# A change to a kernel

A Trainium2 kernel in raw Bass. Each change is traced through the code before it is run; then its result is given, and at the end why.

## The inputs

From the reference program:

~~~python
kernel_name = 'mk_conv_seq_d2_conv_nchw64_4b49e2'
~~~

The reference program's inputs, by name, type and shape:

~~~text
x: float32 [8, 64, 128, 128]
L0_conv_Wq: float32 [64, 64]
L0_conv_bq: float32 [64]
L0_conv_Wk: float32 [64, 64]
L0_conv_bk: float32 [64]
L0_conv_dw0: float32 [64, 1, 5, 1]
L0_conv_bdw0: float32 [64]
L0_conv_pw0: float32 [64, 64]
L0_conv_bpw0: float32 [64]
L0_conv_g0: float32 [64]
L0_conv_be0: float32 [64]
L0_conv_dw1: float32 [64, 1, 1, 5]
L0_conv_bdw1: float32 [64]
L0_conv_pw1: float32 [64, 64]
L0_conv_bpw1: float32 [64]
L0_conv_g1: float32 [64]
L0_conv_be1: float32 [64]
L0_conv_Wh: float32 [64, 128]
L0_conv_bh: float32 [64]
L0_conv_Wo: float32 [64, 64]
L0_conv_bo: float32 [64]
L0_conv_Wp: float32 [64, 64]
L0_conv_bp: float32 [64]
L0_conv_gn: float32 [64]
L0_conv_bn_: float32 [64]
L1_conv_in_proj_w: float32 [256, 64]
L1_conv_conv_w: float32 [128, 4]
L1_conv_conv_b: float32 [128]
L1_conv_x_proj_w: float32 [36, 128]
L1_conv_dt_proj_w: float32 [128, 4]
L1_conv_dt_proj_b: float32 [128]
L1_conv_A_log: float32 [128, 16]
L1_conv_D: float32 [128]
L1_conv_out_proj_w: float32 [64, 128]
L1_conv_proj_w: float32 [64, 64]
L1_conv_proj_b: float32 [64]
L1_conv_ln_g: float32 [64]
L1_conv_ln_b: float32 [64]
~~~

## The kernel

This version passes the check below. Parts that the changes do not touch are left out, as marked.

~~~python
import math
from contextlib import ExitStack
import numpy as np
import concourse.bass as bass
from concourse import mybir
F32 = mybir.dt.float32
BF16 = mybir.dt.bfloat16
ALU = mybir.AluOpType
ACT = mybir.ActivationFunctionType
AX = mybir.AxisListType
LN_EXP = "natural_log_exp_and_others"
P = 128
B, C, H, W = 8, 64, 128, 128
HP, WP = H // 2, W // 2
N = HP * WP
TB = 512
NQ = N // TB
# ... lines 18 to 23 stand in the diff
PADH = HP + 4
D = 128
S = 16
TAPS = 4
EPS = 1e-5
INV_STD = float(1.0 / np.sqrt(1.0 + 1e-5))
TILES = B * H * W // TB
TPI = TILES // B
# ... lines 32 to 34 left out
LAYOUT = [
# ... lines 36 to 40 left out
    ("gn", 128, 64), ("bn", 128, 64), ("gavg", 128, 128), ("eps", 128, 1),
# ... lines 42 to 54 left out
def attention_phase(nc, x, small, rows, zn):
    with ExitStack() as ctx:
# ... lines 57 to 60 left out
        def sem(name):
            return ctx.enter_context(nc.semaphore(name))
# ... lines 63 to 67 left out
        xin = [sb(f"xin{i}", [P, 16, W]) for i in range(2)]
        rowsum = sb("rowsum", [P, 8, W])
        xb = sb("xb", [P, PADH * WP])
        xv = xb[0:64, :].rearrange("p (h w) -> p h w", w=WP)
        xh = xb[64:128, :].rearrange("p (h w) -> p h w", w=WP + 4)
        yc = sb("yc", [P, N])
        yx = sb("yx", [P, TB])
# ... lines 75 to 99 left out
        dwq = sb("dwq", [P, 5])
# ... lines 101 to 115 left out
        pe_passed = sem("a_pe_passed")
        pool_passed = sem("a_pool_passed")
        dve_passed = sem("a_dve_passed")
        zeroed = sem("zeroed")
        x_in = [sem(f"x_in{i}") for i in range(2)]
        rows_added = sem("rows_added")
        pooled = [sem(f"pooled{i}") for i in range(2)]
# ... lines 123 to 128 stand in the diff
        gap_v = sem("gap_v")
        tg_ready = sem("tg_ready")
        qk_mm = sem("qk_mm")
        sig_done = sem("sig_done")
        kb_done = sem("kb_done")
        kf_done = sem("kf_done")
        kh_done = sem("kh_done")
        ka_done = sem("ka_done")
        v_mm = sem("v_mm")
        v_done = sem("v_done")
        gelu_done = sem("gelu_done")
        ph_mm = sem("ph_mm")
# ... lines 141 to 160 left out
        def queries(p, ch, lo=0, hi=P):
# ... lines 162 to 164 left out
        def _(sp):
# ... lines 166 to 169 left out
            for i in range(TAIL // 64):
                o = HEAD + B * N + 64 * i
                sp.dma_start(zn[o:o + 64, :], zeros[0:64, :]).then_inc(pads_out, 16)
            def load_x(b):
                with sp.Fori(0, 4) as c2:
                    for s in range(2):
                        sp.wait_ge(pooled[s], (b * 4 + c2) * 2)
                        for h in range(2):
                            sp.dma_start(xin[s][64 * h:64 * h + 64, :, :].rearrange("p h w -> p (h w)"),
                                         x[b, :, bass.ds((c2 * 2 + s) * 2048, 2048)]).then_inc(x_in[s], 16)
# ... lines 180 to 188 left out
            with sp.Fori(0, B - 2) as b:
# ... lines 190 to 192 left out
            for b in (B - 2, B - 1):
                store_zn(b, range(NQ))
            for s in range(2):
                sp.wait_ge(zn_out[s], 16 * B * NQ // 2)
            sp.wait_ge(pads_out, 16 * (1 + TAIL // 64))
        @block.gpsimd
        def _(pool):
# ... lines 200 to 204 left out
            def pooling(b):
                with pool.Fori(0, 4) as c2:
                    for s in range(2):
                        c = c2 * 2 + s
                        pool.wait_ge(x_in[s], (b * 4 + c2 + 1) * 32)
                        pool.wait_ge(pooled[1 - s], (b * 4 + c2 + s) * 2)
                        pool.tensor_tensor(rowsum[:, :, :], xin[s][:, 0:16:2, :], xin[s][:, 1:16:2, :],
                                           ALU.add).then_inc(rows_added, 1)
                        pool.wait_ge(rows_added, (b * 4 + c2) * 2 + s + 1)
                        pool.tensor_tensor(xv[:, bass.ds(2 + c * 8, 8), :], rowsum[0:64, :, 0:W:2],
# ... lines 215 to 264 stand in the diff
            dve.tensor_scalar(dwq[:, :], w("dw"), 0.25, None, ALU.mult).then_inc(setup_v, 1)
            dve.tensor_scalar(woq[:, 0:C], w("woT"), 0.25, None, ALU.mult).then_inc(setup_v, 1)
            for i in range(2):
                dve.tensor_scalar(sbr[:, i:i + 1], w(f"g{i}"), INV_STD, None, ALU.mult).then_inc(setup_v, 1)
            dve.wait_ge(setup_v, 4)
            for i in range(2):
                dve.tensor_scalar(pws[:, i, :], w(f"pw{i}"), sbr[:, i:i + 1], None, ALU.mult).then_inc(setup_v, 1)
            for i in range(2):
                dve.scalar_tensor_tensor(tbr[:, i, 0:1], w(f"bpw{i}"), sbr[:, i:i + 1], w(f"be{i}"),
                                         ALU.mult, ALU.add).then_inc(setup_v, 1)
            dve.wait_ge(setup_p, 2)
            dve.tensor_scalar(wc[:, :], st[0][:, 0:P], C ** -0.5, None, ALU.mult).then_inc(setup_v, 1)
            dve.tensor_scalar(bqq[:, 0:1], st[1][:, 0:1], w("bh"), C ** -0.5, ALU.add, ALU.mult).then_inc(setup_v, 1)
# ... lines 278 to 281 left out
            dve.tensor_scalar(woq[:, C:2 * C - 1], s1[1][0:64, 0:C - 1], 0.25, None, ALU.mult).then_inc(setup_v, 1)
            dve.tensor_copy(bov[:, C:2 * C - 1], mb[:, 0:C - 1]).then_inc(setup_v, 1)
            def tap(b, ch, k):
                yv = yc[0:64, bass.ds(ch * TB, TB)].rearrange("p (h w) -> p h w", w=WP)
                rows_k = xv[:, bass.ds(ch * 8 + k, 8), :]
                if k == 0:
                    dve.wait_ge(ph_mm, b * NQ)
                    dve.tensor_scalar(yv, rows_k, dwq[0:64, 0:1], None, ALU.mult).then_inc(tap_v, 1)
                else:
                    dve.wait_ge(tap_v, (b * NQ + ch) * 5 + k)
                    dve.scalar_tensor_tensor(yv, rows_k, dwq[0:64, k:k + 1], yv, ALU.mult,
                                             ALU.add).then_inc(tap_v, 1)
# ... lines 294 to 303 left out
            def shift_row(g, par):
                dve.wait_ge(mh_done, g + 1)
                for lo in (32, 96):
                    dve.scalar_tensor_tensor(mneg[par][lo:lo + 32, :], s1[0][lo:lo + 32, :], -1.0,
                                             mneg[par][lo:lo + 32, :], ALU.mult,
                                             ALU.subtract).then_inc(mneg_done, 1)
            def quotients(b, p, j):
# ... lines 311 to 314 left out
                for qb in range(4):
                    vq = vv[p][:, j * 4 + qb, 0:C]
                    dve.scalar_tensor_tensor(z[:, qb, :], zt[:, qb, 0:C], rden[:, qb:qb + 1], vq,
                                             ALU.mult, ALU.add).then_inc(z_step, 1)
# ... lines 319 to 322 left out
            def variances(g):
                dve.wait_ge(z_step, g * 9 + 9)
                dve.sem_inc(dve_passed, 1)
                for qb in range(4):
                    dve.bn_aggr(mv[:, qb, :], stats[:, qb, :]).then_inc(var_done, 1)
            def centred(g):
                dve.wait_ge(rstd_done, g + 1)
                dve.wait_ge(var_done, g * 4 + 4)
                for qb in range(4):
                    dve.tensor_scalar(zn1[:, qb, :], z[:, qb, :], mv[:, qb, 0:1], rstd[:, qb:qb + 1],
                                      ALU.subtract, ALU.mult).then_inc(ln_step, 1)
            def normalised(b, j):
# ... lines 335 to 337 left out
                dve.tensor_tensor(zn2[:, :, :], zn1[:, :, :], w("gn").unsqueeze(1).broadcast_to([P, 4, C]),
                                  ALU.mult).then_inc(ln_step, 1)
                dve.wait_ge(ln_step, g * 5 + 5)
                dve.wait_ge(zn_out[s], (b * (NQ // 2) + j2) * 16)
                dve.tensor_tensor(znb[s][:, :, :], zn2[:, :, :], w("bn").unsqueeze(1).broadcast_to([P, 4, C]),
                                  ALU.add).then_inc(zn_ready[s], 1)
            def mean(b):
                for s in range(2):
                    dve.wait_ge(pooled[s], (b + 1) * 8)
                dve.wait_ge(tg_ready, b * 2 * NQ)
                dve.tensor_reduce(gsum[0:64, :], xv[:, 2:2 + HP, :], AX.XY, ALU.add).then_inc(gap_v, 1)
                dve.wait_ge(gap_v, b * 3 + 1)
                for half in range(2):
                    dve.tensor_scalar(gapf[64 * half:64 * half + 64, :], gsum[0:64, :], 1.0 / (16 * N), None,
                                      ALU.mult).then_inc(gap_v, 1)
            def keys_values(b, p, behind):
                def bias_values(ch):
                    dve.wait_ge(v_mm, b * NQ + ch + 1)
                    dve.tensor_tensor(vv[p][:, ch * 4:ch * 4 + 4, 0:2 * C - 1],
                                      mb[:, 0:4 * (2 * C - 1)].rearrange("p (t c) -> p t c", c=2 * C - 1),
                                      bov[:, :].unsqueeze(1).broadcast_to([P, 4, 2 * C - 1]), ALU.add)\
                       .then_inc(v_done, 1)
                t = S1_EARLY
                if behind is not None:
# ... lines 362 to 364 left out
                if behind is not None:
# ... lines 366 to 368 left out
                if behind is not None:
                    dve.wait_ge(pv_mm, behind * (KT // 2))
                    dve.sem_inc(dve_passed, 1)
                for ch in range(NQ):
                    g = b * NQ + ch
                    cols = slice(ch * TB, ch * TB + TB)
# ... lines 375 to 377 left out
                    dve.scalar_tensor_tensor(kb[:, :], st[2 * (ch % 2) + 1][:, :], w("bk"), sg[ch % 2][:, :],
                                             ALU.add, ALU.mult).then_inc(kb_done, 1)
                    dve.wait_ge(kb_done, g + 1)
                    dve.tensor_tensor(kt[p][:, cols], kb[:, :], kt[p][:, cols], ALU.add).then_inc(kf_done, 1)
                    if behind is not None and t < 32:
# ... lines 383 to 385 left out
                    if behind is not None and t < 32:
                        maximum(behind, t + 1)
                        t += 2
                    if behind is None and ch >= 2:
                        for own in range(4 * (ch - 2), 4 * (ch - 1)):
                            maximum(0, own)
            def chunk(b, p, j, first, more):
# ... lines 393 to 399 left out
                for t in range(32):
# ... lines 401 to 406 left out
                    if t == 11 and before:
                        variances(g - 1)
# ... lines 409 to 412 left out
                    if t > 11 and todo:
                        tap(b + 1, *todo.pop(0))
                if deferred:
                    keys_values(b + 1, 1 - p, g + 1)
                if not last:
                    shift_row(g + 1, (j + 1) % 2)
                if more and j == 1:
                    mean(b + 1)
# ... lines 421 to 430 stand in the diff
            shift_row(0, 0)
            image(0, 0, True, True)
            with dve.Fori(0, (B - 2) // 2) as b2:
                for s in range(2):
                    image(b2 * 2 + s + 1, 1 - s, False, True)
            image(B - 1, 1, False, False)
            quotients(B - 1, 1, NQ - 1)
            moments(B * NQ - 1)
            variances(B * NQ - 1)
            centred(B * NQ - 1)
            normalised(B - 1, NQ - 1)
        @block.scalar
        def _(act):
# ... lines 444 to 450 left out
            def rstds(g):
                act.wait_ge(var_done, g * 4 + 4)
                act.activation(lnv[:, :], mv[:, :, 1], ACT.Ln, bias=w("eps")).then_inc(setup_a, 1)
                act.wait_ge(setup_a, g + 1)
                act.activation(rstd[:, :], lnv[:, :], ACT.Exp, scale=-0.5).then_inc(rstd_done, 1)
            def scaled(p, ch, half):
                cols, rows_c, tops = slice(ch * TB, ch * TB + TB), slice(ch * 8, ch * 8 + 8), slice(ch * 8 + 2, ch * 8 + 10)
                lo = 64 * half
                src = xv[:, tops, :] if half == 0 else xh[:, rows_c, 2:2 + WP]
                act.activation(kt[p][lo:lo + 64, cols].rearrange("p (h w) -> p h w", w=WP), src, ACT.Copy,
                               scale=gapf[lo:lo + 64, :]).then_inc(tg_ready, 1)
            def round_keys(b, p, ch):
                act.wait_ge(kf_done, b * NQ + ch + 1)
# ... lines 464 to 470 stand in the diff
                    act.activation(yc[:, cols], yc[:, cols], ACT.Gelu, bias=w("bdw")).then_inc(gelu_done, 2)
                for ch in range(NQ):
                    g = b * NQ + ch
                    act.wait_ge(qk_mm, g * 2 + 1)
                    act.wait_ge(kb_done, g - 1) if ch > 0 else act.wait_ge(kb_done, g)
                    act.activation(sg[ch % 2][:, :], st[2 * (ch % 2)][:, :], ACT.Sigmoid, bias=w("bq"))\
# ... lines 477 to 481 left out
                    cols = slice(ch * TB, ch * TB + TB)
                    act.wait_ge(ph_mm, g + 1)
                    act.activation(queries(p, ch), ob[:, :], ACT.Identity, bias=bqq[:, 0:1]).then_inc(qf_done, 1)
# ... lines 485 to 513 left out
            def image(b, p, first, more):
                for j in range(NQ):
                    chunk(b, p, j, first, more)
# ... lines 517 to 524 left out
            image(0, 0, True, True)
            with act.Fori(0, (B - 2) // 2) as b2:
                for s in range(2):
                    image(b2 * 2 + s + 1, 1 - s, False, True)
            image(B - 1, 1, False, False)
            outputs(B * NQ - 1)
            rstds(B * NQ - 1)
        @block.tensor
        def _(pe):
# ... lines 534 to 546 left out
            def score_block(g, p, j, t):
                pe.wait_ge(s1_max, g * 32 + t - 1) if t >= 2 else pe.wait_ge(s1_max, g * 32)
                kc, qb = t // 4, t % 4
                q = slice(j * TB + qb * P, j * TB + qb * P + P)
# ... lines 551 to 553 left out
            def rounded(b, t):
                if t % 4 == 0:
                    if t == 0:
                        pe.wait_ge(qm_done, b * NQ + 1)
                    pe.wait_ge(ka_done, b * NQ + t // 4 + 1)
                    pe.sem_inc(pe_passed, 1)
            def max_rows(g):
                pe.wait_ge(mq_done, g + 1)
                for qb in range(4):
                    mm = pe.matmul(s1[0][:, qb * P:qb * P + P], mq[:, qb:qb + 1].broadcast_to([P, P]), w("ident"),
# ... lines 564 to 578 left out
            def keys_queries(b, p, behind, pq):
                def gates(ch):
                    g = b * NQ + ch
                    cols = slice(ch * TB, ch * TB + TB)
                    pe.wait_ge(tg_ready, g * 2 + 2)
                    pe.wait_ge(kb_done, g - 1 if ch > 0 else g)
                    if ch == 0 and behind is not None:
                        pe.wait_ge(exp_done, behind * KT)
                    pe.sem_inc(pe_passed, 1)
# ... lines 588 to 591 left out
                def own_values(ch):
                    pe.wait_ge(v_done, b * NQ + ch)
                    if ch == 0 and behind is not None:
                        pe.wait_ge(z_step, (behind - 1) * 9)
                    pe.sem_inc(pe_passed, 1)
                    for t in range(4):
                        o = 2 * WP + (ch * 4 + t) * P
                        mm = pe.matmul(mb[:, t * (2 * C - 1):(t + 1) * (2 * C - 1)], xb[0:64, o:o + P], woq[:, :],
                                       start=True, stop=True)
                    mm.then_inc(v_mm, 1)
                def own_queries(ch):
                    g = b * NQ + ch
                    pe.wait_ge(gelu_done, g + 1)
                    if ch == 0:
                        if behind is not None:
# ... lines 607 to 609 left out
                    pe.matmul(ob[:, :], wc[:, :], yc[:, ch * TB:ch * TB + TB], start=True,
                              stop=True).then_inc(ph_mm, 1)
                if behind is not None:
# ... lines 613 to 616 left out
                if behind is not None:
# ... lines 618 to 620 left out
                if behind is not None:
# ... lines 622 to 624 left out
                for ch in range(NQ):
                    own_queries(ch)
                    if behind is not None and t < 32:
# ... lines 628 to 630 left out
                    if behind is not None and t < 32:
                        score_block(behind, pq, NQ - 1, t + 1)
                        t += 2
                    if behind is not None and ch == NQ - 2:
# ... lines 635 to 637 left out
                    if behind is None and ch >= 2:
# ... lines 639 to 641 left out
            def chunk(b, p, j, first, more):
# ... lines 643 to 670 left out
                for u in range(KT // 4):
                    if not begun or u >= 1:
                        pe.wait_ge(exp_done, g * KT + 4 * u - 2)
                    pe.sem_inc(pe_passed, 1)
# ... lines 675 to 679 left out
                    pe.sem_inc(pe_passed, 1)
# ... lines 681 to 703 left out
            def image(b, p, first, more):
                for j in range(NQ):
                    chunk(b, p, j, first, more)
# ... lines 707 to 711 left out
            image(0, 0, True, True)
            with pe.Fori(0, (B - 2) // 2) as b2:
                for s in range(2):
                    image(b2 * 2 + s + 1, 1 - s, False, True)
            image(B - 1, 1, False, False)
            weighted(B * NQ - 1, 1, KT - 4)
            weighted(B * NQ - 1, 1, KT - 2)
            project(B * NQ - 1)
# ... lines 720 to 731 left out
def mamba_phase(nc, zn, crow, small, sel, up, out):
    with ExitStack() as ctx:
# ... lines 734 to 737 left out
        def sem(name):
            return ctx.enter_context(nc.semaphore(name))
        skip = AT["gavg"][0] - P
        wt = sb("m_small", [P, NCOL - skip])
        def w(name):
            o, r, c = AT[name]
            return wt[0:r, 0:P] if name == "ident" else wt[0:r, o - skip:o - skip + c]
# ... lines 745 to 773 left out
        sl = sb("sl", [P, TB])
# ... lines 775 to 786 left out
        ubank = psum("ubank")
        vbank = psum("vbank")
        small_in = sem("m_small_in")
        pe_passed = sem("m_pe_passed")
        pool_passed = sem("m_pool_passed")
        ini_v = sem("ini_v")
# ... lines 793 to 803 left out
        v_mm = sem("m_v_mm")
        bc_mm = sem("bc_mm")
        ct_done = sem("ct_done")
# ... lines 807 to 812 left out
        bcs_done = sem("bcs_done")
# ... lines 814 to 821 left out
        dl_done = sem("dl_done")
# ... lines 823 to 834 left out
        var_mm = sem("var_mm")
        lnr_done = sem("lnr_done")
# ... lines 837 to 843 left out
        def _(sp):
# ... lines 845 to 852 left out
            def spread(tau, par, count, first):
                sp.wait_ge(ct_done, tau + 1)
# ... lines 855 to 859 left out
                for k in range(4):
                    sp.dma_start(cc[par][:, 4 * k:4 * k + 4, :].rearrange("p n t -> p (n t)"),
                                 crow[par:par + 1, 4 * k * TB:(4 * k + 4) * TB].broadcast_to([P, 4 * TB]))\
# ... lines 863 to 865 left out
                sp.dma_start(cc[par][:, S:S + NB, :].rearrange("p n t -> p (n t)"),
                             crow[par:par + 1, S * TB:(S + NB) * TB].broadcast_to([P, NB * TB]))\
                  .then_inc(b_in[par], 16)
            sp.sem_inc(out_dma[1], 32)
# ... lines 870 to 875 left out
            with sp.Fori(0, B) as b:
                with sp.Fori(0, PAIRS // 2) as i:
# ... lines 878 to 896 left out
        def _(pool):
            def prep(n, tau, par):
                if n == 7:
                    pool.wait_ge(ev_done, tau + 1)
                    pool.wait_ge(ed_done, tau + 1)
                    pool.wait_ge(l2_done, tau)
                    pool.sem_inc(pool_passed, 1)
                    pool.tensor_tensor(cv[:, :], ed[:, :], ev[:, :], ALU.subtract).then_inc(cv_done, 1)
                if n == 8:
                    pool.wait_ge(cv_done, tau + 1)
                    pool.wait_ge(lv_done, tau + 1)
                    pool.wait_ge(dl_done, tau)
                    pool.tensor_tensor(l2[:, :], lv[:, :], cv[:, :], ALU.subtract).then_inc(l2_done, 1)
                if n == 12:
                    pool.wait_ge(dl_done, tau + 1)
                    pool.wait_ge(xc_done, tau + 1)
                    pool.tensor_tensor(du[par][:, :], dl[par][:, :], xc[par][:, :], ALU.mult).then_inc(du_done, 1)
# ... lines 914 to 916 left out
            def residual(pair, q, k):
# ... lines 918 to 920 left out
                pool.tensor_tensor(ot[q][:, :], so[:, :], ures[q][:, :], ALU.add).then_inc(add_done, 1)
            def inputs(k, g, par, count, first):
# ... lines 923 to 925 left out
                pool.tensor_tensor(dbp[:, k, :], cc[par][:, S + k, :], du[par][:, :], ALU.mult).then_inc(dbp_done, 1)
            def step(n, g, par, count, first):
# ... lines 928 to 935 left out
                pool.tensor_tensor(pr[:, n % 8, :], h[:, n, :], cc[par][:, n, :], ALU.mult).then_inc(prod_done, 1)
            for n in range(K):
                prep(n, 0, 0)
            for n in range(K):
                step(n, 0, 0, 1, True)
                prep(n, 1, 1)
            with pool.Fori(0, B) as b:
                with pool.Fori(0, PAIRS // 2) as i:
                    for u in range(4):
# ... lines 945 to 948 left out
                        for n in range(K):
                            step(n, g + 1, 1 - s, pair + s + 1, False)
                            post(n, s, pair, pp, k)
                            prep(n, g + 2, s)
            residual(TILES // 2, 1, TILES // 4)
        @block.vector
        def _(dve):
            dve.memset(h[:, :, TB - 1:TB], 0.0).then_inc(ini_v, 1)
            dve.memset(pbank[:, :], 0.0).then_inc(ini_v, 1)
            dve.memset(ures[1][:, :], 0.0).then_inc(ini_v, 1)
            dve.wait_ge(small_in, 48)
            dve.tensor_tensor(tapw[:, 0, :], w("inT")[:, 0:P], w("tapA"), ALU.mult).then_inc(ini_v, 1)
            dve.tensor_tensor(tapw[:, 1, :], w("inT")[:, 0:P], w("tapB"), ALU.mult).then_inc(ini_v, 1)
            dve.wait_ge(ini_a, 1)
            dve.tensor_scalar(a[:, :], aexp[:, :], -1.0, None, ALU.mult).then_inc(ini_v, 1)
            dve.wait_ge(ini_p, 3)
            dve.tensor_copy(wdl[:, :], bbank[0][:, 0:P]).then_inc(ini_v, 1)
            dve.tensor_copy(wg[:, :], bbank[1][0:64, 0:64]).then_inc(ini_v, 1)
            dve.tensor_copy(pbc[:, :], bbank[2][:, 0:1]).then_inc(ini_v, 1)
            dve.wait_ge(ini_p, 4)
            dve.tensor_copy(wf[:, :], bbank[3][:, 0:64]).then_inc(ini_v, 1)
            dve.tensor_scalar(neg[:, :], w("ident")[0:64, 0:64], -1.0, None, ALU.mult).then_inc(ini_v, 1)
            dve.tensor_scalar(dskip[:, :], w("ident"), w("Dv"), None, ALU.mult).then_inc(ini_v, 1)
            dve.memset(u2[0][0:64, 0:2], 0.0).then_inc(ini_v, 1)
            dve.memset(u2[0][64:128, 0:3], 0.0).then_inc(ini_v, 1)
            def prep(n, tau, par, first):
                if n == 11:
                    dve.wait_ge(rv_done, tau + 1)
                    dve.wait_ge(l2_done, tau + 1)
                    if not first:
                        dve.wait_ge(da_done, (tau - 2) * S + max(DECAY_AT))
                        dve.wait_ge(du_done, tau - 1)
                    dve.tensor_tensor(dl[par][:, :], l2[:, :], vbank[:, :], ALU.add).then_inc(dl_done, 1)
            def post(n, g, s, pair):
                if n == 3:
# ... lines 984 to 986 left out
                    dve.tensor_tensor(yb[s][:, :], ybank[:, :], sz[s][:, :], ALU.mult).then_inc(yb_done, 1)
            def quotient(pair):
                dve.wait_ge(rs_done, pair + 1)
                dve.wait_ge(add_done, pair)
                dve.scalar_tensor_tensor(qn[:, :], pbank[:, :], pbc[:, :], rs[:, :], ALU.add,
                                         ALU.mult).then_inc(qn_done, 1)
            def inputs(n, g, par):
# ... lines 994 to 998 left out
                dve.tensor_tensor(bbank[n % 4][:, :], bbank[n % 4][:, :], du[par][:, :], ALU.mult)\
                   .then_inc(db_done, 1)
            def step(n, g, par, first):
# ... lines 1002 to 1017 left out
                dve.tensor_tensor_scan(h[:, n, :], decay, inp, h[:, n, TB - 1:TB],
                                       ALU.mult, ALU.add).then_inc(scan_done, 1)
            for n in range(K):
                prep(n, 0, 0, True)
            inputs(0, 0, 0)
            for n in range(K):
                step(n, 0, 0, True)
                prep(n, 1, 1, True)
            with dve.Fori(0, B) as b:
                with dve.Fori(0, PAIRS // 2) as i:
                    for u in range(4):
# ... lines 1029 to 1034 left out
                        for n in range(K):
                            step(n, g + 1, 1 - s, False)
                            post(n, g, s, pair)
                            prep(n, g + 2, s, False)
            quotient(TILES // 2)
        @block.scalar
        def _(act):
            act.wait_ge(small_in, 48)
            act.preload_act_table_set(LN_EXP)
            act.activation(aexp[:, :], w("Alog"), ACT.Exp).then_inc(ini_a, 1)
            act.wait_ge(ini_v, 14)
            def prep(n, tau, par, count, start, first, pair=None):
                if n == -1:
                    if not start:
                        act.wait_ge(u2_done, tau * 2)
                        if not first:
                            act.wait_ge(conv_mm, tau - 1)
                            act.wait_ge(z_mm, tau - 1)
                            act.wait_ge(ures_done, tau - 1)
                        act.copy(u2[par][0:64, 0:2], u2[1 - par][0:64, TB:TB + 2]).then_inc(hist_done, 1)
                        act.copy(u2[par][64:128, 0:3], u2[1 - par][64:128, TB:TB + 3]).then_inc(hist_done, 1)
                    act.wait_ge(u_mm, tau + 1)
                    act.copy(u2[par][0:64, 2:2 + TB], ubank[0:64, :]).then_inc(u2_done, 1)
                    if not start:
                        act.wait_ge(hist_done, tau * 2)
                    act.copy(u2[par][64:128, 3:3 + TB], ubank[64:128, :]).then_inc(u2_done, 1)
                if n == 1:
# ... lines 1062 to 1065 left out
                    act.activation(xc[par][:, :], vbank[:, :], ACT.Silu, bias=w("convb")).then_inc(xc_done, 1)
                    if not start:
# ... lines 1068 to 1070 left out
                        act.activation(sz[1 - par][:, :], ubank[:, :], ACT.Silu).then_inc(sz_done, 1)
                    if pair is not None:
                        finish(pair)
                    act.preload_act_table_set(LN_EXP)
                if n == 4:
                    act.wait_ge(v_mm, tau + 1)
                    act.wait_ge(cv_done, tau)
                    act.activation(av[:, :], vbank[:, :], ACT.Abs, bias=w("dtb")).then_inc(abs_done, 1)
# ... lines 1079 to 1081 left out
                    act.copy(bcs[par][:, :], ubank[0:96, :]).then_inc(hi_done, 1)
# ... lines 1083 to 1086 left out
                    act.copy(ct, ubank[96:96 + S + NB, :]).then_inc(ct_done, 1)
                    act.wait_ge(ev_done, tau + 1)
                    act.wait_ge(dl_done, tau)
                    act.activation(e1[:, :], ev[:, :], ACT.Identity, bias=1.0).then_inc(e1_done, 1)
                    act.wait_ge(l2_done, tau)
                    act.wait_ge(e1_done, tau + 1)
                    act.activation(ed[:, :], e1[:, :], ACT.Identity, bias=-1.0).then_inc(ed_done, 1)
                    act.wait_ge(ed_done, tau + 1)
                    act.activation(lv[:, :], e1[:, :], ACT.Ln).then_inc(lv_done, 1)
                if n == 5:
                    act.activation(vbank[:, :], vbank[:, :], ACT.Relu, bias=w("dtb")).then_inc(rv_done, 1)
                if n == 7:
                    act.wait_ge(rest_mm, tau + 1)
                    act.copy(bcs[par][0:64, :], ubank[0:64, :]).then_inc(mid_done, 1)
                if n == 10:
                    act.wait_ge(last_mm, tau + 1)
                    act.copy(bcs[par][0:32, :], ubank[0:32, :]).then_inc(bcs_done, 1)
            def finish(pair):
                act.wait_ge(qn_done, pair + 1)
# ... lines 1106 to 1112 stand in the diff
            def post(n, g, s, pair, pp):
                if n == -3 and s == 0:
                    roots(pair)
                if n == -2:
                    lo, shift = 64 * s, 2 + s
                    act.wait_ge(u2_done, g * 2 + 2)
                    act.wait_ge(add_done, pair)
                    act.copy(ures[pp][lo:lo + 64, :], u2[s][lo:lo + 64, shift:shift + TB]).then_inc(ures_done, 1)
                if n == 8 and s == 1:
                    act.wait_ge(pc_mm, pair + 1)
                    act.wait_ge(var_mm, pair)
                    act.activation(sl[:, :], pbank[:, :], ACT.Square, bias=pbc[:, :]).then_inc(sq_done, 1)
            def decay(n, g, par, first):
                c = g * S + n
                if n == 0:
                    act.wait_ge(dl_done, g + 1)
                if n in POOL_B:
                    if not first or n >= 4:
                        act.wait_ge(scan_done, c - 3)
                    to = bbank[n % 4][:, :]
                else:
                    if not first or n >= 8:
                        act.wait_ge(scan_done, c - 7)
                    to = da[:, n % 8, :]
                act.activation(to, dl[par][:, :], ACT.Exp, scale=a[:, n:n + 1]).then_inc(da_done, 1)
# ... lines 1138 to 1145 left out
            for n in range(-3, K):
                prep(n, 0, 0, None, True, True)
            for n in range(LEAD):
                decay(n, 0, 0, True)
            for n in (-3, -2, -1):
                prep(n, 1, 1, 1, False, True)
            for n in range(K):
                step(n, 0, 0, True)
                prep(n, 1, 1, 1, False, True)
            with act.Fori(0, B) as b:
                with act.Fori(0, PAIRS // 2) as i:
                    for u in range(4):
                        s, pp = u % 2, u // 2
                        g, pair = b * TPI + i * 4 + u, b * PAIRS + i * 2 + pp
                        for n in range(K, S):
                            step(n, g, s, False)
                            post(n - S, g, s, pair, pp)
                            prep(n - S, g + 2, s, pair + s + 1, False, False)
                        for n in range(K):
                            step(n, g + 1, 1 - s, False)
                            post(n, g, s, pair, pp)
                            prep(n, g + 2, s, pair + s + 1, False, False, pair if s == 0 else None)
            roots(TILES // 2)
            finish(TILES // 2)
        @block.tensor
        def _(pe):
            pe.wait_ge(small_in, 48)
            pe.matmul(bbank[0][:, 0:P], w("xpdt"), w("dtT"), start=True, stop=True).then_inc(ini_p, 1)
            pe.matmul(bbank[1][0:64, 0:64], w("proj"), w("cent")[:, 0:64], start=True, stop=True).then_inc(ini_p, 1)
            pe.matmul(bbank[2][:, 0:1], w("cent"), w("projb"), start=True, stop=True).then_inc(ini_p, 1)
            pe.wait_ge(ini_v, 9)
            pe.matmul(bbank[3][:, 0:64], w("outp"), wg[:, :], start=True, stop=True).then_inc(ini_p, 1)
# ... lines 1178 to 1183 stand in the diff
                    pe.sem_inc(pe_passed, 1)
                    for k, lo, hi in ((0, 0, P), (1, P, 3 * P), (2, 3 * P, 4 * P)):
                        for half in range(2):
# ... lines 1187 to 1197 stand in the diff
                    if not start:
                        pe.matmul(ubank[:, :], w("inT")[0:64, P:2 * P], u2[1 - par][0:64, 2:2 + TB], start=True,
                                  stop=True).then_inc(z_mm, 1)
                if n == 3:
                    pe.wait_ge(xc_done, tau + 1)
                    pe.matmul(vbank[:, :], wdl[:, :], xc[par][:, :], start=True, stop=True).then_inc(v_mm, 1)
                    pe.wait_ge(sz_done, tau)
                    pe.matmul(ubank[:, :], w("xpT"), xc[par][:, :], start=True, stop=True).then_inc(bc_mm, 1)
                if n == 6:
                    pe.wait_ge(hi_done, tau + 1)
                    pe.sem_inc(pe_passed, 1)
                    pe.matmul(ubank[0:64, :], neg[:, :], bcs[par][0:64, :], start=False, stop=True,
                              skip_group_check=True).then_inc(rest_mm, 1)
                if n == 9:
                    pe.wait_ge(mid_done, tau + 1)
                    pe.sem_inc(pe_passed, 1)
                    pe.matmul(ubank[0:32, :], neg[0:32, 0:32], bcs[par][0:32, :], start=False, stop=True,
                              skip_group_check=True).then_inc(last_mm, 1)
            def post(n, g, pair):
                if n == 5:
                    pe.wait_ge(yb_done, g + 1)
                    pe.wait_ge(qn_done, pair + 1)
                    pe.sem_inc(pe_passed, 1)
                    for half in range(2):
# ... lines 1222 to 1232 stand in the diff
                if n == 0:
                    pe.wait_ge(bcs_done, g + 1)
                    pe.wait_ge(mid_done, g + 1)
                if not first or n >= 4:
                    pe.wait_ge(scan_done, g * S + n - 3)
# ... lines 1238 to 1259 left out
            for n in range(-3, K):
                prep(n, 0, 0, 1, True)
            for n in range(AHEAD):
                spread_b(n, 0, 0, True)
            for n in (-3, -2, -1):
                prep(n, 1, 1, 1)
            for n in range(K):
                step(n, 0, 0, True)
                prep(n, 1, 1, 1)
            with pe.Fori(0, B) as b:
                with pe.Fori(0, PAIRS // 2) as i:
                    for u in range(4):
                        s, pp = u % 2, u // 2
# ... lines 1273 to 1282 stand in the diff
    zn = nc.dram_tensor("zn_tokens", (HEAD + B * N + TAIL, C), F32, kind="Internal").ap()
    crow = nc.dram_tensor("c_rows", (2, (S + NB) * TB), F32, kind="Internal").ap()
    attention_phase(nc, x, small, rows, zn)
    mamba_phase(nc, zn, crow, small, sel, up, out)
def upsampling():
# ... lines 1288 to 1302 left out
def constants():
# ... lines 1304 to 1306 left out
    for t in range(TPI + 4):
        for r, first in enumerate((-1, 0, 0, 1)):
            for half in range(2):
                row = 2 * (t % TPI) + first + half
                if 0 <= row < HP:
                    rows = slice(64 * half, 64 * half + 64)
                    up[t, rows, r] = m[4 * (t % TPI) + r, row] * colw[rows]
    sel = np.zeros((96, S, P), np.float32)
    for part in range(3):
        for n in range(S):
            sel[32 * part + n, n, :] = 1
# ... lines 1318 to 1320 left out
    return {"ident": eye,
            "gavg": np.kron(np.eye(2), np.full((64, 64), 1 / 64)).astype(np.float32),
            "cent": np.concatenate([eye[:64, :64] - np.float32(1 / 64)] * 2, 1),
            "eps": np.full((P, 1), EPS, np.float32)}, sel.reshape(96, -1), up.reshape(-1, 4 * P), rows
def kernel(**inputs):
# ... lines 1326 to 1333 left out
    over = lambda v: np.broadcast_to(v.reshape(1, -1), (P, v.size))
# ... lines 1335 to 1340 left out
    tap = l1("conv_w")
    taps = lambda i, j: np.concatenate([np.broadcast_to(tap[:, i], (64, P)), np.broadcast_to(tap[:, j], (64, P))], 0)
    xp = l1("x_proj_w")
    gap = np.zeros((P, 16), np.float32)
    ops.update({
        "wqk": np.concatenate([np.concatenate([l0("Wq").T] * 2, 1), np.concatenate([l0("Wk").T] * 2, 1)], 0),
        "woT": l0("Wo").T, "wo": l0("Wo"), "wp": l0("Wp"), "basis": basis,
        "boK": np.broadcast_to(col(l0("bo")), (64, P)), "wpX": twice(wp_x), "pw0": l0("pw0"), "pw1": l0("pw1"),
# ... lines 1349 to 1364 left out
    arrays = {"x": np.ascontiguousarray(a["x"]).reshape(B, C, H * W), "small": small,
# ... lines 1366 to 1368 left out
    out = nc.dram_tensor("out", (B, C, H * W), F32, kind="ExternalOutput").ap()
    program(nc, *args, out)
    r = _run(nc, [arrays], core_ids=[0])
    return r.results[0]["out"].reshape(B, C, H, W)
~~~

## The check

Each version is built for the chip and then run in the instruction-level simulator with its race detector on. The run must end, and the outputs must be finite and agree with the reference within bounds. A version can fail by a data race, a semaphore race, a deadlock, NaN or inf, wrong values, a read of memory that it has not written, or a refusal by the build. The simulator fills memory that was never written with NaN and refuses most reads of bytes that still belong to an earlier tile. The race detector takes semaphore waits and drains, with what follows from them, as order. Queue order serves between TensorE's matmuls and transposes, except in the row-tile case below; on another engine it does not order a compute instruction's write after an earlier compute instruction's read, whatever the distance. It also counts as data races, when nothing orders them, two engines on one PSUM bank and 32-partition quadrant, reads included; two matmuls from different row tiles of one tiling mode into one bank and quadrant; and two Pool instructions in which different Q7 cores both read or both write the same 16 partitions, the cores being counted from each operand's start partition. A wait on an engine's compute instruction covers its earlier compute instructions. Most reads of SBUF or PSUM bytes last written under another tensor's name are refused, padding included.

## Change 1, to the kernel above

~~~diff
--- before.py
+++ after.py
@@ -18,6 +18,8 @@
 KT = N // P
 S1_BETWEEN = (1, 2, 4, 5)
 S1_EARLY = 12
+POOL_ROWS = 2
+LATE = NQ - POOL_ROWS
 S1_FIRST = 8
 ROW_T = 30
 RSTD_T = 16
@@ -123,6 +125,7 @@
         tap_v = sem("tap_v")
         tap_x = sem("tap_x")
         tap_h = sem("tap_h")
+        tap_d = sem("tap_d")
         setup_v = sem("setup_v")
         setup_p = sem("setup_p")
         setup_a = sem("setup_a")
@@ -215,50 +218,71 @@
                                            rowsum[0:64, :, 1:W:2], ALU.add).then_inc(pooled[s], 1)
                         pool.tensor_tensor(xh[:, bass.ds(c * 8, 8), 2:2 + WP], rowsum[64:128, :, 0:W:2],
                                            rowsum[64:128, :, 1:W:2], ALU.add).then_inc(pooled[s], 1)
-            def horizontal(b):
-                pool.wait_ge(pooled[0], (b + 1) * 8)
-                pool.wait_ge(pooled[1], (b + 1) * 8)
-                pool.wait_ge(gelu_done, b * NQ)
-                pool.wait_ge(ph_mm, b * NQ)
+            def horizontal(ch, n):
+                part = slice(ch * TB, ch * TB + TB)
+                yh = yc[64:128, part].rearrange("p (h w) -> p h w", w=WP)
+                tx = yx[64:128, :].rearrange("p (h w) -> p h w", w=WP)
+                for k in range(5):
+                    tap = dwq[64:128, k:k + 1].unsqueeze(2).broadcast_to([64, 8, WP])
+                    to = yh if k == 0 else tx
+                    if k >= 1:
+                        pool.wait_ge(tap_h, n * 5 + k)
+                    pool.tensor_tensor(to, xh[:, ch * 8:ch * 8 + 8, k:k + WP], tap, ALU.mult)\
+                        .then_inc(tap_h if k == 0 else tap_x, 1)
+                    if k > 0:
+                        pool.wait_ge(tap_x, n * 4 + k)
+                        pool.tensor_tensor(yh, yh, to, ALU.add).then_inc(tap_h, 1)
+            def first_image():
                 pool.wait_ge(setup_v, 4)
-                for ch in range(NQ):
-                    part = slice(ch * TB, ch * TB + TB)
-                    yh = yc[64:128, part].rearrange("p (h w) -> p h w", w=WP)
-                    tx = yx[64:128, :].rearrange("p (h w) -> p h w", w=WP)
-                    for k in range(5):
-                        tap = dwq[64:128, k:k + 1].unsqueeze(2).broadcast_to([64, 8, WP])
-                        to = yh if k == 0 else tx
-                        if k >= 1:
-                            pool.wait_ge(tap_h, (b * NQ + ch) * 5 + k)
-                        pool.tensor_tensor(to, xh[:, ch * 8:ch * 8 + 8, k:k + WP], tap, ALU.mult)\
-                            .then_inc(tap_h if k == 0 else tap_x, 1)
-                        if k > 0:
-                            pool.wait_ge(tap_x, (b * NQ + ch) * 4 + k)
-                            pool.tensor_tensor(yh, yh, to, ALU.add).then_inc(tap_h, 1)
+                for c in range(NQ):
+                    s, h = c % 2, slice(2 + c * 8, 10 + c * 8)
+                    pool.wait_ge(x_in[s], (c // 2 + 1) * 32)
+                    pool.wait_ge(pooled[1 - s], (c + 1) // 2 * 2) if c > 0 else None
+                    pool.wait_ge(tap_h, min((c - 1) // 2, POOL_ROWS) * 5) if c > 2 else None
+                    pool.sem_inc(pool_passed, 1)
+                    pool.tensor_tensor(rowsum[:, :, :], xin[s][:, 0:16:2, :], xin[s][:, 1:16:2, :],
+                                       ALU.add).then_inc(rows_added, 1)
+                    pool.wait_ge(rows_added, c + 1)
+                    pool.tensor_tensor(xh[:, c * 8:c * 8 + 8, 2:2 + WP], rowsum[64:128, :, 0:W:2],
+                                       rowsum[64:128, :, 1:W:2], ALU.add).then_inc(pooled[s], 1)
+                    if c % 2 == 0 and 2 <= c <= 2 * POOL_ROWS:
+                        pool.wait_ge(pooled[0], c)
+                        horizontal(c // 2 - 1, c // 2 - 1)
             def rests(b, p):
                 for ch in range(NQ):
                     cols = slice(ch * TB, ch * TB + TB)
                     pool.wait_ge(qh_done, b * NQ + ch + 1)
                     pool.wait_ge(ka_done, b * NQ + ch)
-                    pool.wait_ge(tap_h, (b + 1) * 5 * NQ)
+                    pool.wait_ge(tap_h, ((b + 1) * NQ - LATE) * 5)
                     pool.sem_inc(pool_passed, 1)
                     pool.tensor_tensor(qm[:, cols], queries(p, ch), qh[:, cols], ALU.subtract).then_inc(qm_done, 1)
                     pool.wait_ge(kh_done, b * NQ + ch + 1)
                     pool.wait_ge(qm_done, b * NQ + ch + 1)
                     pool.tensor_tensor(ka[p][64:128, cols], kt[p][64:128, cols], ka[p][64:128, cols],
                                        ALU.subtract).then_inc(ka_done, 1)
-            with pool.Fori(0, B // 2) as b2:
+            def image(b, p):
+                pool.wait_ge(tap_h, (b * NQ - LATE) * 5)
+                pool.wait_ge(v_mm, b * NQ)
+                pool.wait_ge(tg_ready, b * 2 * NQ)
+                pool.wait_ge(tap_v, b * NQ * 5)
+                pool.wait_ge(tap_d, LATE * 5)
+                pool.wait_ge(ka_done, b * NQ)
+                pool.sem_inc(pool_passed, 1)
+                pooling(b)
+                pool.wait_ge(pooled[0], (b + 1) * 8)
+                pool.wait_ge(pooled[1], (b + 1) * 8)
+                pool.wait_ge(gelu_done, b * NQ)
+                pool.wait_ge(ph_mm, b * NQ)
+                for ch in range(NQ):
+                    horizontal(ch, b * NQ - LATE + ch)
+                rests(b, p)
+            first_image()
+            pool.wait_ge(pooled[1], 8)
+            rests(0, 0)
+            with pool.Fori(0, (B - 2) // 2) as b2:
                 for p in range(2):
-                    b = b2 * 2 + p
-                    pool.wait_ge(tap_h, b * 5 * NQ)
-                    pool.wait_ge(v_mm, b * NQ)
-                    pool.wait_ge(tg_ready, b * 2 * NQ)
-                    pool.wait_ge(tap_v, b * NQ * 5)
-                    pool.wait_ge(ka_done, b * NQ)
-                    pool.sem_inc(pool_passed, 1)
-                    pooling(b)
-                    horizontal(b)
-                    rests(b, p)
+                    image(b2 * 2 + p + 1, 1 - p)
+            image(B - 1, 1)
         @block.vector
         def _(dve):
             dve.wait_ge(small_in, 32)
@@ -421,10 +445,31 @@
             def image(b, p, first, more):
                 for j in range(NQ):
                     chunk(b, p, j, first, more)
+            def across(ch, k):
+                n = ch - POOL_ROWS
+                yh = yc[64:128, ch * TB:ch * TB + TB].rearrange("p (h w) -> p h w", w=WP)
+                cols_k = xh[:, ch * 8:ch * 8 + 8, k:k + WP]
+                if k == 0:
+                    dve.tensor_scalar(yh, cols_k, dwq[64:128, 0:1], None, ALU.mult).then_inc(tap_d, 1)
+                else:
+                    dve.wait_ge(tap_d, n * 5 + k)
+                    dve.scalar_tensor_tensor(yh, cols_k, dwq[64:128, k:k + 1], yh, ALU.mult,
+                                             ALU.add).then_inc(tap_d, 1)
+            for c in range(NQ):
+                dve.wait_ge(rows_added, c + 1)
+                dve.tensor_tensor(xv[:, 2 + c * 8:10 + c * 8, :], rowsum[0:64, :, 0:W:2],
+                                  rowsum[0:64, :, 1:W:2], ALU.add).then_inc(pooled[c % 2], 1)
+                if c > 0:
+                    dve.wait_ge(pooled[c % 2], (c // 2 + 1) * 2)
+                    dve.wait_ge(pooled[1 - c % 2], (c + 1) // 2 * 2)
+                    for k in range(5):
+                        tap(0, c - 1, k)
             mean(0)
-            with dve.Fori(0, NQ) as ch:
+            for k in range(5):
+                tap(0, NQ - 1, k)
+            for ch in range(POOL_ROWS, NQ):
                 for k in range(5):
-                    tap(0, ch, k)
+                    across(ch, k)
             keys_values(0, 0, None)
             for t in range(24, 32):
                 maximum(0, t)
@@ -464,7 +509,8 @@
                 act.copy(ka[p][:, ch * TB:ch * TB + TB], kt[p][:, ch * TB:ch * TB + TB]).then_inc(kh_done, 1)
             def keys_queries(b, p):
                 act.wait_ge(tap_v, (b + 1) * NQ * 5)
-                act.wait_ge(tap_h, (b + 1) * 5 * NQ)
+                act.wait_ge(tap_h, ((b + 1) * NQ - LATE) * 5)
+                act.wait_ge(tap_d, LATE * 5)
                 act.wait_ge(setup_v, 14)
                 for half in range(4):
                     cols = slice(half * 2 * TB, half * 2 * TB + 2 * TB)
@@ -1106,7 +1152,7 @@
                 act.activation(so[:, :], qn[:, :], ACT.Silu, bias=w("lnb"), scale=w("lng")).then_inc(so_done, 1)
             def roots(pair):
                 act.wait_ge(var_mm, pair)
-                act.activation(sl[:, :], vbank[:, :], ACT.Ln, bias=w("eps")).then_inc(lnr_done, 1)
+                act.activation(sl[:, :], ubank[:, :], ACT.Ln, bias=w("eps")).then_inc(lnr_done, 1)
                 act.wait_ge(lnr_done, pair + 1)
                 act.wait_ge(qn_done, pair)
                 act.activation(rs[:, :], sl[:, :], ACT.Exp, scale=-0.5).then_inc(rs_done, 1)
@@ -1178,6 +1224,8 @@
             pe.wait_ge(ini_v, 14)
             def prep(n, tau, par, count, start=False, pair=None):
                 if n == -3:
+                    if pair is not None:
+                        pe.wait_ge(lnr_done, pair + 1)
                     pe.wait_ge(zw_in[par], count * 64)
                     pe.wait_ge(bcs_done, tau)
                     pe.wait_ge(ct_done, tau)
@@ -1187,11 +1235,9 @@
                             mm = pe.matmul(ubank[64 * half:64 * half + 64, lo:hi], zw[par][:, k, :],
                                            upw[par][:, lo:hi], start=True, stop=True)
                     mm.then_inc(u_mm, 1)
-                if n == 0:
+                if n == -1:
                     pe.wait_ge(u2_done, tau * 2 + 2)
                     pe.wait_ge(dl_done, tau)
-                    if pair is not None:
-                        pe.wait_ge(lnr_done, pair + 1)
                     pe.matmul(vbank[:, :], tapw[:, 0, :], u2[par][:, 2:2 + TB], start=True, stop=False)
                     pe.matmul(vbank[:, :], tapw[:, 1, :], u2[par][:, 0:TB], start=False, stop=True)\
                       .then_inc(conv_mm, 1)
@@ -1222,11 +1268,12 @@
                         mm = pe.matmul(pbank[64 * half:64 * half + 64, :], wf[:, :], yb[half][:, :], start=True,
                                        stop=True)
                     mm.then_inc(pc_mm, 1)
-                if n == 12:
+                if n == 10:
                     pe.wait_ge(sq_done, pair + 1)
-                    pe.wait_ge(dl_done, g + 3)
+                    pe.wait_ge(bcs_done, g + 3)
+                    pe.wait_ge(ct_done, g + 3)
                     pe.sem_inc(pe_passed, 1)
-                    pe.matmul(vbank[:, :], w("gavg"), sl[:, :], start=True, stop=True).then_inc(var_mm, 1)
+                    pe.matmul(ubank[:, :], w("gavg"), sl[:, :], start=True, stop=True).then_inc(var_mm, 1)
             def spread_b(n, g, par, first):
                 if n in POOL_B:
                     return
@@ -1273,10 +1320,10 @@
                         g, pair = b * TPI + i * 4 + u, b * PAIRS + i * 2 + pp
                         for n in range(K, S):
                             step(n, g, s, False)
-                            prep(n - S, g + 2, s, pair + 2)
+                            prep(n - S, g + 2, s, pair + 2, False, pair if s == 0 else None)
                         for n in range(K):
                             step(n, g + 1, 1 - s, False)
-                            prep(n, g + 2, s, pair + 2, False, pair if s == 0 else None)
+                            prep(n, g + 2, s, pair + 2)
                             if s == 1:
                                 post(n, g, pair)
 def program(nc, x, small, sel, up, rows, out):
~~~

### Trace

1. The diff in order.
 - Constants: `POOL_ROWS = 2`, so `LATE = 6` (`NQ = 4096 // 512 = 8`). New semaphore `tap_d`.
 - Pool: `horizontal(ch, n)` is now per chunk. `first_image()` does rowsum, the `xh` sum and two horizontal chunks. Later images run through `image(b, p)`; `tap_h` counts drop by 30.
 - DVE: `across` runs six horizontal chunks on `yc[64:128]`. The first image's `xv` sums move to DVE and increment `pooled`; taps interleave.
 - ACT `keys_queries`: new `tap_h` count, plus `tap_d >= 30`.
 - ACT `roots`: Ln reads `ubank` instead of `vbank`.
 - PE: the `lnr_done` wait moves to prep n = -3, the conv to n = -1, and the variance matmul to n = 10 into `ubank`. The `pair` argument moves to the K..S loop.

2. Does `pooled`, now fed by two engines, let a wait pass on the wrong increments? Chunk c adds one from Pool (`xh`) and one from DVE (`xv`) to `pooled[c % 2]`. Pool at c=1 waits `pooled[0] >= 2`, at c=2 `pooled[1] >= 2`, at c=3 `pooled[0] >= 4`, at c=7 `pooled[0] >= 8`. Chunk c+1 thus cannot start before both increments of chunk c, so c+2 cannot supply a missing one. SP's second load of a slot waits for 2, and further increments of that slot need that very load. Image 1 begins from 8 and 8. The counts are unambiguous.

3. `rowsum` reuse: DVE reads `rowsum[0:64]` after `rows_added >= c + 1`, and Pool rewrites it only after the `pooled[1 - s]` wait, which needs DVE's increment. Both directions are ordered.

4. Pool cores: rowsum starts at partition 0, while the `xh` sum and horizontal start at 64, so core 0 and core 4 touch the same partitions. Rowsum then `xh`: `rows_added` wait. `xh` then the next rowsum: `pooled` wait. Horizontal runs at c=2 and c=4; rowsum c=3 waits `min(1, 2) * 5 = 5` and c=5 waits 10. `rests(0, 0)` waits `pooled[1] >= 8` and `tap_h >= 10`. Each change of core mapping has a wait.

5. Horizontal reads: at c=2 chunk 0 needs `xh` rows 0-7, covered by `pooled[0] >= 2`; at c=4 chunk 1 was covered by `pooled[1] >= 2` back at c=2. In image 1, `n = 8 - 6 = 2`: first waits are `tap_h >= 11` and `tap_x >= 9`, against 10 and 8 from the first image. At b=7, n runs 50 to 57; the final `tap_h` is 290, and `((8) * 8 - 6) * 5 = 290`.

6. DVE taps: `tap(0, c-1, k)` reads `xv` rows up to `(c-1)*8 + 11 = 8c + 3`; chunk c wrote up to `8c + 9`, and the two `pooled` waits cover c and c-1. Chunk 7 reads rows to 67 after `mean(0)`. `tap_v` numbering stays `ch * 5 + k`. The lines that zero the pads are left out.

7. `across`: all operands and the pointer scalar start at partition 64, so the quadrants agree. `tap_d` waits run 1..4 up to 26..29, ending at 30. ACT's Gelu waits for 30, and Pool's image 1 waits 30 before overwriting `xh`. DVE may legally write this SBUF, and Pool writes only chunks 0 and 1 of the same half.

8. Conv at n = -1: `vbank` must be free of tile tau-1. The wait `dl_done >= tau` covers DVE's read, which itself waits `rv_done`, hence ACT's Abs, Silu and Relu on that bank. `u2_done` covers the input. The variance no longer uses this bank, so dropping `lnr_done` here loses nothing. Part of PE's step lines is left out, so the slack of the earlier position cannot be summed.

9. Variance at n = 10: PE waits `bcs_done >= g + 3` and `ct_done >= g + 3`. Tile g+2's last ACT reads of `ubank` are those copies (`bcs_done` at n == 10), so the bank is drained. Next PE write: prep -3 with `lnr_done >= pair + 1`, after ACT's Ln. ACT runs `post(-3)` before `prep(-3)`, so no cycle appears. In steady state the bank hand-over is ordered.

10. First trip of `roots`: what does it read? At b=0, i=0, u=0, `pair = 0`, and `act.wait_ge(var_mm, pair)` is `>= 0`, passing at once. No variance matmul has run, since the first is at s == 1 of that pair. Ln therefore reads what the prologue left in the bank.

11. Previously that bank was `vbank`, whose last write in prep of tile 1 was n == 5: `act.activation(vbank[:, :], vbank[:, :], ACT.Relu, ...)`. It was non-negative, so Ln with bias `eps` (1e-5) was finite.

12. Now it is `ubank`. The last writes for tile 1 are `pe.matmul(ubank[:, :], w("xpT"), xc...)`, then subtractions into rows 0:64 and 0:32 only. Rows 64:96 keep the full projection, copied as the high part; the rows from 96 are copied to `ct`. These are signed x_proj results, not variances, and nothing rectifies them. Could tile 2's data replace them first? No: PE's prep(-3, 2) is called with pair 0 and waits `lnr_done >= 1`, which this Ln itself gives. It would be signed data as well.

13. Is the read unordered or unwritten? ACT's prep n == 10 waited `last_mm >= 2`, so the read is ordered, and the full bank was written. The fault lies in the values: many elements are below -1e-5, and Ln of a negative argument is NaN. The Trainium skill describes special results for NaN and infinities but gives no value for Ln of a negative; mathematically there is none.

14. Does the NaN travel? `sl` goes to `rs` through Exp, where NaN stays NaN. `quotient(0)` on DVE computes `(pbank + pbc) * rs`; `pbank` was set to 0, which does not remove NaN. `finish(0)` applies Silu into `so`, and Pool's residual adds `ures[1]`, set to 0. This dummy pair's results were finite before; now NaN runs down the whole chain. Whether SP stores that `ot` is in left-out lines. `sl`, `rs` and `qn` are later overwritten whole, so real pairs need not inherit it.

15. Weighing: the attention half closes at each place traced, its riskiest access being `rowsum`, closed by the `pooled` waits. The order in the second phase closes too. The certain event is the first Ln on signed `ubank` data, on every schedule. The forecast is NaN on the way, at `roots(0)`. What remains open is whether a dummy pair's NaN that is overwritten would be let through.

Verdict before the run: it produces NaN or inf (chance of passing: 22 in 100).

### Result

The version produced NaN or inf.

~~~text
NonfiniteError: dt.float32@ubank_set:[[512, 128], [1, 512]]_acted has 13711 nan elements, 20.92132568359375%
~~~

## Trying a fix

Steps 10 to 13 found it: `roots(0)` passes `var_mm >= 0` and takes Ln of tile 1's signed projection. The message fits that read of `ubank`: 13711 of its 128 x 512 = 65536 elements, 20.92 percent, come out nan.

~~~diff
--- before.py
+++ after.py
@@ -837,4 +837,5 @@
         pool_passed = sem("m_pool_passed")
         ini_v = sem("ini_v")
+        ubank_pos = sem("ubank_pos")
         ini_a = sem("ini_a")
         ini_p = sem("ini_p")
@@ -1199,4 +1200,7 @@
                 step(n, 0, 0, True)
                 prep(n, 1, 1, 1, False, True)
+            act.wait_ge(bcs_done, 2)
+            act.activation(ubank[:, :], ubank[:, :], ACT.Relu).then_inc(ubank_pos, 1)
+            act.wait_ge(ubank_pos, 1)
             with act.Fori(0, B) as b:
                 with act.Fori(0, PAIRS // 2) as i:
~~~

Relu leaves the dummy pair's input at zero or above, so Ln with `eps` is finite. `bcs_done >= 2` orders the write after both tiles' ACT reads, and `ubank_pos` orders Ln after it. PE's next write to `ubank` waits for `lnr_done >= 1`, which follows that Ln, so neither a bank race nor a cycle arises. The remaining risk is a later fault hidden by the early stop, perhaps in lines left out. Chance of passing: 85 in 100.

The patched version passed the check.

The run confirms that a non-negative `ubank` before the first Ln passes the check; the patched version was not run on a chip. Relu gives the pair-0 Ln a defined argument, and the rest of the change stands. The patch changes only values of the dummy pair, which are meaningless with or without it, so it likely only quiets the check; that rests partly on the left-out store lines. No run tested the two waits apart from the Relu. The printed lines show no other place to mend.

## Why change 1 failed

The deciding rule is that Ln of a negative argument is not finite. It comes from mathematics and from the message; the Trainium skill, in "ScalarE: Activation LUTs", says that zeros, NaN and infinities go to per-function constants. Before the change, tile 1's Relu on `vbank` protected the first Ln.

On a chip likely only the checker objects: the passing kernel's pair-0 result was meaningless too, and `sl`, `rs`, `qn` and both banks are overwritten whole later. The store lines are left out; not run.

The trace in hindsight. The forecast was right. Steps 10 to 13 decided it and hold: `var_mm >= 0` passes at once, the old bank held Relu output, and the new one holds signed projections. The recounts hold too: `tap_h` ends at 58 * 5 = 290, the last tap reads row 67, `tap_d` ends at 30, and `n` runs 50 to 57.

The doubt in step 15, whether a NaN later overwritten would be let through, is settled: the check stops at the Ln. Step 13's open value for a negative argument is settled for the simulator as NaN. Step 14's path beyond `sl` was not run and leans on left-out store lines. The patched version leaves the attention changes and the new bank order as they are, and its run raised no complaint about the places closed in steps 2 to 9.

To carry over. When a change moves an operand of a software pipeline to another buffer, here a PSUM bank, look at the first trip, where the wait count is 0: find what the prologue leaves in the new buffer and whether the function, here Ln, is defined on it.
